# A change to a kernel

A Trainium2 kernel in raw Bass. Each change is traced through the code before it is run; then its result is given, and at the end why.

## The inputs

From the reference program:

~~~python
kernel_name = 'mk_decoder_postln_d2_seqx_r8_83b1b7'
~~~

The reference program's inputs, by name, type and shape:

~~~text
x: float32 [8, 128, 512]
ctx_4096: float32 [8, 128, 512]
L0_attn_Wq: float32 [512, 512]
L0_attn_bq: float32 [512]
L0_attn_Wk: float32 [512, 512]
L0_attn_bk: float32 [512]
L0_attn_Wv: float32 [512, 512]
L0_attn_bv: float32 [512]
L0_attn_Wo: float32 [512, 512]
L0_attn_bo: float32 [512]
L0_ffn_base_W: float32 [512, 512]
L0_ffn_gate_W: float32 [28, 512]
L0_ffn_lora_A: float32 [28, 8, 512]
L0_ffn_lora_B: float32 [28, 512, 8]
L1_attn_Wqkv: float32 [1536, 512]
L1_attn_q_ln_w: float32 [512]
L1_attn_q_ln_b: float32 [512]
L1_attn_k_ln_w: float32 [512]
L1_attn_k_ln_b: float32 [512]
L1_attn_Wout: float32 [512, 512]
L1_xattn_Wq: float32 [1536, 512]
L1_xattn_Wk: float32 [384, 512]
L1_xattn_Wv: float32 [384, 512]
L1_xattn_Wo: float32 [512, 1536]
L1_ffn_A: float32 [8, 16, 512]
L1_ffn_B: float32 [8, 512, 16]
L1_ffn_Wr: float32 [8, 512]
L1_ffn_br: float32 [8]
~~~

## The kernel

This version passes the check below. Parts that the changes do not touch are left out, as marked.

~~~python
from contextlib import ExitStack
import numpy as np
import concourse.bass as bass
from concourse import mybir
F32 = mybir.dt.float32
F32R = mybir.dt.float32r
BF16 = mybir.dt.bfloat16
ALU = mybir.AluOpType
ACT = mybir.ActivationFunctionType
AX = mybir.AxisListType.X
P = 128
B, L, D = 8, 128, 512
KT = D // P
SLOTS = 2
TRIPS = B // SLOTS
LAYERS = 6
# ... lines 17 to 32 left out
LH, LR = 8, 16
# ... lines 34 to 39 left out
def shape_constants():
# ... lines 41 to 49 left out
    ctx_even = same.copy()
# ... lines 51 to 71 left out
    for which in range(2):
# ... lines 73 to 87 left out
def nth(trip, per_trip, j, before=0):
    return trip * per_trip + (j + before)
def decoder(nc, a, out):
    A0, AC, MOE, A1, XA, FF = range(LAYERS)
    NORMED_BY_ACT = (MOE,)
    es = ExitStack()
    with es:
# ... lines 95 to 108 left out
        NL = LH * LR + LH
# ... lines 110 to 138 left out
        raw = [sb(f"raw{i}", [P, max(PIECE, KT * NL)]) for i in range(2)]
        w_al, w_bl = raw[0].rearrange("p (k n) -> p k n", k=KT), raw[1][:, 0:D]
# ... lines 141 to 144 left out
        br_row = sb("br_row", [P, LH])
        ident = sb("ident", [P, P])
# ... lines 147 to 151 left out
        half = sb("half", [P, 2])
# ... lines 153 to 157 left out
        st = [sb(f"stats{s}", [P, 176]) for s in both]
# ... lines 159 to 166 left out
        plain_hT = nc.alloc_sbuf_tensor_at("plain_hT", [P, KT, SLOTS, 2, P], F32, offset=at_hT)
        xk_split = sb("xk_split", [XD, SLOTS, 2, XT], F32R)
        bank = [[es.enter_context(nc.psum_tensor(f"bank{s}_{i}", [P, 512], F32)) for i in range(4)] for s in both]
# ... lines 170 to 173 left out
        def xb(trip, s):
            return x_all[:, trip * SLOTS + s, :]
# ... lines 176 to 204 left out
        low = [view(0, 3840 + s * P, P) for s in both]
# ... lines 206 to 215 left out
                  + [(4 * WIDE // P, j * NARROW, j, WIDE, NARROW) for j in range(4)])
        KEY_TILES = (2, 0, 1)
        def xq_of(trip, g):
            return first_xq if (trip, g) == (0, 0) else xq_parts
        def xq_banks(trip, g):
            return bank[0][2], bank[0][0] if (trip, g) == (0, 0) else bank[1][2]
        def two_heads(trip, g):
# ... lines 223 to 228 stand in the diff
        ld_w0 = [sem(f"ld_w0_{n}") for n in "vo"]
        ld_c = sem("ld_c")
        consts_ready = sem("consts_ready")
        w0_hi = sem("w0_hi")
        w0_ready = sem("w0_ready")
        raw_loaded = [sem(f"raw_loaded{i}") for i in range(2)]
        w_split = sem("w_split")
# ... lines 236 to 303 left out
        mixedT_psum = sem("mixedT_psum")
        mixedT_ready = sem("mixedT_ready")
        inner_hi = per_slot("inner_hi")
        low_ready = sem("low_ready")
        cross_added = sem("cross_added")
        ff_psum = sem("ff_psum")
        ff_added = sem("ff_added")
        ff_var = sem("ff_var")
        ff_rstd = sem("ff_rstd")
        ff_ready = sem("ff_ready")
# ... lines 314 to 346 left out
        QKBN, QKMV, QKRSTD = slice(12, 24), slice(24, 28), slice(28, 30)
# ... lines 348 to 353 left out
        def ff_slots(trip):
            return (LAGBN, LAGMV, LAGRSTD, LAGSHIFT) if trip + 1 < TRIPS else (BN, MV, RSTD, SHIFT)
        def seq(trip, y, j=1):
            return nth(trip, 1, j, {A0: 0, MOE: 1, A1: 2, XA: 3}[y] * TRIPS)
        def branched(trip, y, j=1):
# ... lines 359 to 417 left out
        def row_of(trip, s, per=1, j=1):
            return nth(trip * SLOTS + s, per, j)
        def mix(trip, s, y):
            return row_of(trip + (TRIPS if y == FF else 0), s)
# ... lines 422 to 449 left out
        def pieces_from_A1():
            xo = all_tiles("w_xo", AT_XO, NXO, D)
            n = NXG // P
            return (all_tiles("w_xv", AT_XV, KT, NKV) + columns_of_xq(1) + xo[0:n] + columns_of_xq(2) + xo[n:2 * n]
                    + columns_of_xq(3) + xo[2 * n:]
                    + [(a["w_al"].rearrange("p k n -> p (k n)"), KT * NL, P, AT_AL, KT * NL)] + all_tiles("w_bl", AT_BL, 1, D))
# ... lines 456 to 458 left out
        def halves(pieces, p):
            _, n, parts, at, span = pieces[p]
# ... lines 461 to 465 left out
        def _(sp):
            def row(src, b):
                return src[bass.ds(b, 1)].rearrange("b p d -> (b p) d")
            def load_x(b):
                sp.dma_start(x_all[:, b, :], row(a["x"], b)).then_inc((*x_loaded, x_third)[b] if b < RING else x_rest, 16)
            def fetch(pieces, trip, per_trip, before, which):
                for p, (src, n, parts, _, _) in list(enumerate(pieces))[which]:
                    sp.wait_ge(w_split, nth(trip, per_trip, FREE + p - 1, before))
                    sp.dma_start(raw[p % 2][0:parts, 0:n], src).then_inc(raw_loaded[p % 2], 16)
            def load_context(src, b, s):
                sp.dma_start(cin[s][:, :], row(src, b)).then_inc(c_loaded[s], 16)
# ... lines 477 to 483 stand in the diff
            for i, n in enumerate("qk"):
                for k in range(KT):
                    at = slice(k * D, (k + 1) * D)
                    sp.dma_start(raw_w0(i)[:, at], a["w0_" + n][:, at]).then_inc(ld_w0_tiles[i][k], 16)
                sp.dma_start(by_column[i], a["b" + n].partition_broadcast(P)).then_inc(ld_c, 16)
            sp.dma_start(small[:, :], a["small"]).then_inc(ld_c, 16)
            sp.dma_start(causal, a["masks"][:, P:]).then_inc(ld_c, 16)
            load_x(1)
            sp.dma_start(raw_w0(2), a["w0_v"]).then_inc(ld_w0[0], 16)
            sp.dma_start(bv_row, a["bv"].partition_broadcast(P)).then_inc(ld_rows, 16)
            load_x(2)
            sp.dma_start(bo_row, a["bo"].partition_broadcast(P)).then_inc(ld_rows, 16)
            sp.dma_start(br_row[:, :], a["br"].partition_broadcast(P)).then_inc(ld_rows, 16)
            def rows_of_maxima(l, b):
                sp.wait_ge(max_rows, batch(l, b))
                for e in range(2):
                    at = HD * (1 - e)
                    sp.dma_start(qk[b % RING][at:P:PAD, e, :, :], nmT[b % 2][e * H // 2:(e + 1) * H // 2, :]).then_inc(max_loaded[b % 2], 16)
            def extra_rows(l, b):
                sp.wait_ge(qk_rows, batch(l, b, 2, 2))
                for e in range(2):
                    if (l, b, e) != (0, 0, 0):
                        for g in range(GROUPS):
                            at = g * PAD + HD * (1 - e) + 1
                            sp.dma_start(qk[b % RING][at:at + 4, e:e + 3:2, :, :], a["extra"][l, e, g]).then_inc(extra_loaded[b % 2], 16)
            def self_attention(l):
# ... lines 510 to 512 left out
                for i in range(FIRST, LAST):
# ... lines 514 to 516 left out
                    if l == 0 and i == STEPS * B - 2:
                        sp.wait_ge(exp_ready, step(0, STEPS * (B - 2) - 1, 2))
                        sp.dma_start(table[:, :], a["dft"]).then_inc(ld_c, 16)
# ... lines 520 to 527 left out
                    if l == 0 and of_step(i, "kT") == 0:
                        fetch(pieces(0), 0, 2, before, slice(0, 2))
                        sp.dma_start(raw_w0(3), a["w0_o"]).then_inc(ld_w0[1], 16)
# ... lines 531 to 535 left out
            def swapped_rows(b):
                r = SPEC_AT[b]
                if b == 0:
                    for e in range(2):
                        sp.wait_ge(max_loaded[e], 16 * B)
                sp.wait_ge(ctxf_ready, 2 * b + 1)
                sp.dma_start(spec[b][1][1:P // 2, :], spec[b][0][P // 2 + 1:P, :]).then_inc(even_swapped[r], 16)
                sp.dma_start(spec[b][1][P // 2 + 1:P, :], spec[b][0][1:P // 2, :]).then_inc(even_swapped[r], 16)
                sp.wait_ge(ctxf_ready, 2 * b + 2)
                sp.dma_start(spec[b][3][0:P // 2, :], spec[b][2][P // 2:P, :]).then_inc(odd_swapped[r], 16)
                sp.dma_start(spec[b][3][P // 2:P, :], spec[b][2][0:P // 2, :]).then_inc(odd_swapped[r], 16)
            pieces = pieces_during_AC()
            fetch(pieces, 0, 0, PIECES_A0, slice(0, 2))
            for b in range(B):
                swapped_rows(b)
                sp.wait_ge(ctx_psum, 2 * b + 2)
# ... lines 552 to 570 left out
            for s in both:
                sp.wait_ge(stored[s], 16 * TRIPS)
        @block.tensor
        def _(pe):
            mm = nc.tensor.matmul
            def mm3(dst, lhs, rhs, start, stop):
                mm(dst, lhs[1], rhs[0], start=start, stop=False)
                mm(dst, lhs[0], rhs[1], start=False, stop=False)
                return mm(dst, lhs[0], rhs[0], start=False, stop=stop)
# ... lines 580 to 584 left out
            def x_to_features(trip, s, y, b):
                if y == MOE:
                    pe.wait_ge(mixture_ready, trip * SLOTS + s + 1)
                else:
                    pe.wait_ge(x_ready[s], seq(trip, {XA: A1, FF: XA}[y]))
                for m in range(KT):
                    ins = nc.tensor.transpose(bank[s][b][:, m * P:(m + 1) * P], xb(trip, s)[:, m * P:(m + 1) * P], ident[:, :])
# ... lines 592 to 610 left out
            def x_rows_turned(l, b):
# ... lines 612 to 623 left out
                for m in range(KT):
                    ins = nc.tensor.transpose(m_bank[u % 2][:, m * P:(m + 1) * P], x_all[:, b, m * P:(m + 1) * P], ident[:, :])
# ... lines 626 to 638 left out
            def rows_turned(l, i, b):
# ... lines 640 to 642 left out
                for m in range(KT):
                    ins = nc.tensor.transpose(m_bank[u % 2][:, m * P:(m + 1) * P], tok[i][:, m * P:(m + 1) * P], ident[:, :])
                ins.then_inc(m_full[u % 2], 1)
            def maxima_turned(l, b):
# ... lines 647 to 649 left out
                nc.tensor.transpose(m_bank[u % 2][:, 0:P], nm[b % 2], ident[:, :]).then_inc(m_full[u % 2], 1)
            def hide_later(banks, turned_over, order):
                for n in range(2):
                    for g in order:
                        at = slice(g * PAD, (g + 1) * PAD)
                        ins = mm(tiles(banks[n][:, :])[at, :, at], ident16[at, at],
# ... lines 656 to 658 left out
            def scores(l, i):
# ... lines 660 to 673 left out
                for m in range(KT):
                    at = slice(m * P, (m + 1) * P)
                    if scored(i):
                        for n in range(2):
                            g = slice((2 * rows + n) * PAD, (2 * rows + n + 1) * PAD)
                            ins = mm(s_bank[n][:, at], qk[b % RING][g, e, m, :], qk[b % RING][g, 2 + e, m, :], start=m == 0, stop=True,
                                     skip_group_check=True)
                    if scored(j):
                        for n in range(2):
                            g = slice((2 * rows_c + n) * PAD, (2 * rows_c + n + 1) * PAD)
                            ins = mm(t_bank[n][:, at], qk[c % RING][g, 2 + f, m, :], qk[c % RING][g, f, m, :], start=m == 0, stop=True,
# ... lines 685 to 690 left out
            def weigh_values(l, b, e):
# ... lines 692 to 694 left out
                for m in range(KT):
                    for g in range(GROUPS):
                        h = HT * m + 2 * g + e
                        ins = mm(r_bank[e][g * PAD:(g + 1) * PAD, m * P:(m + 1) * P], vv[b % 2][:, h * PAD:(h + 1) * PAD],
# ... lines 699 to 736 left out
            def x_spectrum(b):
# ... lines 738 to 743 left out
                mm(bank[0][2][:, :], DX, x_all[:, b, :], start=True, stop=True).then_inc(xf_psum, 1)
            def even_spectrum(b):
# ... lines 746 to 748 left out
                mm(bank[0][0][:, :], DC, cin[b % 2][:, :], start=True, stop=True).then_inc(ctx_psum, 1)
            def odd_spectrum(b):
                pe.wait_ge(xf_ready, b + 1)
                mm(bank[0][2][:, :], DO, cin[b % 2][:, :], start=True, stop=True).then_inc(ctx_psum, 1)
            def correlation(b):
# ... lines 754 to 760 left out
                for m in range(KT):
                    at = slice(m * P, (m + 1) * P)
                    mm(corr_bank[b][:, at], pr[b][0][:, at], I1, start=True, stop=False)
                    ins = mm(corr_bank[b][:, at], pr[b][1][:, at], I2, start=False, stop=True)
                ins.then_inc(corr_psum, 1)
            def lag_weights_to_lags(b):
# ... lines 767 to 774 left out
                for m in range(KT):
                    ins = nc.tensor.transpose(lag_bank[b][1][:, m * P:(m + 1) * P], lage[b % 2][:, m * P:(m + 1) * P], ident[:, :])
                ins.then_inc(lagwT_psum, 1)
            def lag_spectrum(b):
# ... lines 779 to 781 left out
                for i, t in enumerate((DX, DL)):
                    mm(lag_bank[b][i][:, :], t, lagv[b % 2], start=True, stop=True).then_inc(lagf_psum, 1)
            def shifted_sum(b):
# ... lines 785 to 790 left out
                for i, t in enumerate((E1, E2, O1, O2)):
                    if i % 2 == 0:
                        pe.wait_ge(shift_ready, 2 * b + i // 2 + 1)
                    ins = mm(m_bank[b % 2][:, :], t, shifted[b][i], start=i == 0, stop=i == 3)
# ... lines 795 to 822 left out
            def gated_to_rank(trip, s):
                pe.wait_ge(mixed_ready, mix(trip, s, MOE))
                n = GH * ER
                for i in range(2):
                    ins = nc.tensor.transpose(bank[s][2][0:n, i * P:(i + 1) * P], hg[s][:, i * n:(i + 1) * n], ident[:, :])
                ins.then_inc(mixedT_psum, 1)
# ... lines 829 to 847 left out
            def cross_kept_values(trip, s, n):
# ... lines 849 to 852 left out
                elif trip > 0:
                    pe.wait_ge(cross_added, row_of(trip - 1, s))
# ... lines 855 to 862 left out
            def cross_q(trip, g, tiles_of_q=range(XG - 1)):
                for j in tiles_of_q:
                    if j == 0:
# ... lines 866 to 868 left out
                        if trip > 1 and g == 0:
                            pe.wait_ge(ff_added, row_of(trip - 2, 1))
# ... lines 871 to 890 left out
            def cross_probsT(trip, s, g):
                for i in range(2):
                    pe.wait_ge(xpn_ready[s], nth(trip, 2 * XKV, 2 * g + i + 1))
                    for j in range(4):
                        at = (4 * i + j) * P
                        ins = nc.tensor.transpose(bank[s][i][:, j * P:(j + 1) * P], xp[s][:, at:at + P], ident[:, :])
                    ins.then_inc(xpT_psum[s], 1)
            def cross_values(trip, s, g):
# ... lines 899 to 901 left out
                for tile in range(XG * XD // P):
                    for t in range(2):
                        for _, row, j, first, n in [at for at in places if at[0] == tile]:
                            ins = mm(bank[s][0][row:row + n, tile * P:(tile + 1) * P],
# ... lines 906 to 912 left out
                for m in range(n):
                    ins = mm3(bank[s][3][:, :], (hTh[:, m, s, 0, :], hTl[:, m, s, 0, :]), pair(w_xo, ALL, g * n + m),
                              g == 0 and m == 0, g == XKV - 1 and m == n - 1)
                if g == XKV - 1:
                    ins.then_inc(branch_psum[s], 1)
            def routes_and_low(trip, s):
                pe.wait_ge(xT_hi[s], turned(trip, FF))
# ... lines 920 to 935 stand in the diff
            for i in range(FIRST, DRAIN):
                attention_step(0, i)
            maxima_turned(0, B - 1)
            scores(0, DRAIN)
            x_spectrum(0)
            even_spectrum(0)
            odd_spectrum(0)
# ... lines 943 to 1006 left out
            for m in range(KT):
                ins = nc.tensor.transpose(bank[0][0][:, m * P:(m + 1) * P], xb(0, 1)[:, m * P:(m + 1) * P], ident[:, :])
# ... lines 1009 to 1026 left out
            for trip in range(TRIPS):
                more, behind = trip + 1 < TRIPS, trip > 0
                if behind:
# ... lines 1030 to 1032 left out
                if behind:
                    cross_kept_values(trip, 1, 1)
                cross_kept_values(trip, 0, 1)
                for g in range(XKV):
# ... lines 1037 to 1039 left out
                    elif behind:
                        each(routes_and_low, trip - 1)
                    if g > 0:
                        each(cross_out, trip, g - 1)
                    if g + 2 == XKV and behind:
                        pe.wait_ge(xq_ready, nth(trip, XKV, XKV))
                        each(x_to_features, trip - 1, FF, 2)
                    each(cross_probsT, trip, g)
                    each(cross_values, trip, g)
                if behind:
                    each(low_to_rank, trip - 1)
# ... lines 1051 to 1065 stand in the diff
            heads_out(TRIPS - 1, 1)
        @block.scalar
        def _(act):
            av = nc.scalar.activation
            copy = nc.scalar.copy
            def xT_split(trip, s, y, b):
                act.wait_ge(xT_psum[s], turned(trip, y))
                copy(hTh[:, :, s, 1, :], tiles(bank[s][b][:, :])).then_inc(xT_hi[s], 1)
            def xT_copied(trip, s, b):
                act.wait_ge(xT_psum[s], turned(trip, FF))
                copy(plain_hT[:, :, s, 1, :], tiles(bank[s][b][:, :])).then_inc(xT_hi[s], 1)
            def norm_x(trip, s):
                act.wait_ge(ln_rstd[s], normed(trip, MOE, 2))
                av(xb(trip, s), xb(trip, s), ACT.Identity, bias=st[s][:, SHIFT], scale=st[s][:, RSTD]).then_inc(x_ready[s], 1)
            def split_hi(pieces, p, trip, per_trip, done):
                src, hi, _ = halves(pieces, p)
                act.wait_ge(raw_loaded[p % 2], loaded_piece(p, trip, per_trip, done))
                copy(hi, src).then_inc(w_hi, 1)
            def close_layer(trip):
                each(norm_x, trip)
            def x_rows_split(l, b):
                u = m_uses[l, "x", b]
                act.wait_ge(m_full[u % 2], u // 2 + 1)
                copy(x_place(l, b)[0], tiles(m_bank[u % 2][:, :])).then_inc(x_rows_hi, 1)
            def first_tiles(i):
                for k in range(KT):
                    act.wait_ge(ld_w0_tiles[i][k], 16)
                    copy(w_qkv0[i][0][:, k], tiles(raw_w0(i))[:, k]).then_inc(w0_hi, 1)
            def first_weights(i):
                act.wait_ge(ld_w0[i - 2], 16)
                for e in range(2):
                    copy(half_w0(i, 0, e), raw_half(i, e)).then_inc(w0_hi, 1)
# ... lines 1098 to 1120 left out
            def maxima_rows(l, b):
# ... lines 1122 to 1125 left out
                copy(nmT[b % 2], m_bank[u % 2][0:H, 0:P]).then_inc(max_rows, 1)
# ... lines 1127 to 1135 left out
            def o_split(l, b):
# ... lines 1137 to 1139 left out
                copy(hTh[:, :, O_AT[0], O_AT[1], :], tiles(o_sum)).then_inc(o_hi, 1)
# ... lines 1141 to 1161 left out
            def x_spectrum(b):
# ... lines 1163 to 1165 left out
                copy(xf[b % 2][:, :], bank[0][2][:, :]).then_inc(xf_ready, 1)
            def context_spectrum(b, i):
# ... lines 1168 to 1175 left out
                copy(spec[b][2 * i], bank[0][2 * i][:, :]).then_inc(ctxf_ready, 1)
# ... lines 1177 to 1193 left out
            def lag_weightsT(b):
                act.wait_ge(lagwT_psum, b + 1)
                copy(lagv[b % 2], lag_bank[b][1][:, :]).then_inc(lagwT_ready, 1)
            def lag_spectrum(b):
                for i in range(2):
# ... lines 1199 to 1201 left out
                    copy(lagf[i][:, :], lag_bank[b][i][:, :]).then_inc(lagf_ready, 1)
# ... lines 1203 to 1224 left out
            def gated_split(trip, s):
                act.wait_ge(mixedT_psum, mix(trip, s, MOE))
                copy(hTh[0:GH * ER, 0:2, s, 0, :], tiles(bank[s][2][0:GH * ER, 0:2 * P], 2)).then_inc(inner_hi[s], 1)
            def context_split(trip, s):
                act.wait_ge(c_loaded[s], nth(trip, 16, 16, 16 * TRIPS))
                act.wait_ge(branch_psum[s], branched(trip, XA, 0))
                if trip > 1:
                    act.wait_ge(ff_psum, row_of(trip - 2, s))
# ... lines 1233 to 1237 left out
                copy(hTh[:, :, s, 0, :], tiles(cin[s][:, :])).then_inc(inner_hi[s], 1)
            def cross_keys(trip):
                for n_done, i in enumerate(KEY_TILES):
                    act.wait_ge(xk_psum, nth(trip, NKV // P, n_done + 1))
                    for tile, row, g, first, n in places:
                        for s in both:
                            if tile == i:
                                ins = copy(xkT[s][first:first + n, g * XT:(g + 1) * XT],
# ... lines 1246 to 1249 left out
            def cross_kept_values(trip, s, n):
# ... lines 1251 to 1255 left out
                copy(xv[s][:, t * NKV:(t + 1) * NKV], bank_of_xv(trip, s, n)[:, 0:NKV]).then_inc(xv_ready[s], 1)
            def cross_q(trip, g):
# ... lines 1258 to 1261 left out
                copy(hi[:, 0:2, :, :], two_heads(trip, g)[0:XD])
                for j in range(2):
                    copy(fourth[j * NARROW:(j + 1) * NARROW], two_heads(trip, g)[XD:P, j])
                act.wait_ge(xq_psum, n + 2)
                copy(fourth[2 * NARROW:XD], third_head(trip, g)[XD:P]).then_inc(xq_fourth, 1)
                copy(hi[:, 2, :, :], third_head(trip, g)[0:XD])
                act.wait_ge(xq_fourth, nth(trip, XKV, g + 1))
                copy(hi[:, 3, :, :], fourth).then_inc(xq_hi, 1)
            def cross_split(trip, s, g):
# ... lines 1271 to 1273 left out
                copy(xks[s][0], xkT[s][:, g * XT:(g + 1) * XT]).then_inc(xk_hi[s], 1)
# ... lines 1275 to 1284 left out
                    ins.then_inc(xp_ready[s], 1)
            def cross_heads(trip, s, g):
                act.wait_ge(xo_psum[s], nth(trip, XKV, g + 1))
                n = XG * XD // P
                copy(hTh[:, 0:n, s, 0, :], tiles(bank[s][0][:, 0:XG * XD], n)).then_inc(xo_hi[s], 1)
            def route_exp(trip, s):
                act.wait_ge(mixmax_ready, mix(trip, s, FF))
                av(st[s][:, EIGHT], st[s][:, EIGHT], ACT.Exp, bias=st[s][:, ONE_A], scale=1.0,
# ... lines 1293 to 1299 stand in the diff
                av(xb(trip, s), xb(trip, s), ACT.Identity, bias=st[s][:, shift], scale=st[s][:, rs]).then_inc(ff_ready, 1)
            def each(step, trip, *args):
                for s in both:
                    step(trip, s, *args)
            x_rows_split(0, 0)
            for i in range(2):
                first_tiles(i)
            for i in range(FIRST, DRAIN + 1):
# ... lines 1308 to 1368 left out
            copy(hTh[:, :, 1, 1, :], tiles(bank[0][0][:, :])).then_inc(xT_hi[1], 1)
# ... lines 1370 to 1381 left out
            for trip in range(TRIPS):
                more, behind = trip + 1 < TRIPS, trip > 0
                if behind:
# ... lines 1385 to 1388 left out
                if behind:
                    cross_kept_values(trip, 1, 1)
                cross_kept_values(trip, 0, 1)
                if trip > 1:
                    each(ff_norm, trip - 2)
                for g in range(XKV):
# ... lines 1395 to 1397 left out
                    elif behind:
                        each(route_exp, trip - 1)
                    for s in both:
                        if g + 1 < XKV:
                            cross_split(trip, s, g + 1)
                        if g + 2 == XKV and behind and s == 0:
                            each(xT_copied, trip - 1, 2)
                        cross_heads(trip, s, g)
                if behind:
                    each(low_copied, trip - 1)
                if more:
                    each(xT_split, trip + 1, XA, 1)
            xT_copied(TRIPS - 1, 0, 1)
            route_exp(TRIPS - 1, 0)
            xT_copied(TRIPS - 1, 1, 1)
            low_copied(TRIPS - 1, 0)
            route_exp(TRIPS - 1, 1)
# ... lines 1415 to 1421 stand in the diff
            for i in range(FREE):
                nc.gpsimd.memset(raw[i][:, 0:1], 0.0).then_inc(w_split, 1)
            for i in range(2):
                nc.gpsimd.memset(nm[i], 0.0).then_inc(consts_ready, 1)
            pool_taken = [0]
            def steps_done(ins):
                pool_taken[0] += 1
                ins.then_inc(pool_step, 1)
                pool.wait_ge(pool_step, pool_taken[0])
# ... lines 1431 to 1436 left out
            def add_bias(b):
                u = m_uses[0, "x", b]
                pool.wait_ge(m_full[u % 2], u // 2 + 1)
                nc.gpsimd.tensor_tensor(x_all[:, b, :], x_all[:, b, :], bo_row, ALU.add).then_inc(x_biased, 1)
            def qk_tables():
                for i in range(2):
                    for e in range(2):
                        own, aug = row_scale[:, 2 * i + e:2 * i + e + 1], row_shift[:, 2 * i + e:2 * i + e + 1]
                        nc.gpsimd.tensor_scalar(qk_scale[:, i, e, :], norm_w[:, i, :], own, None, ALU.mult).then_inc(consts_ready, 1)
                        nc.gpsimd.tensor_scalar(qk_shift[:, i, e, :], norm_b[:, i, :], own, aug, ALU.mult, ALU.add).then_inc(consts_ready, 1)
            def token_rstd(i, b):
                pool.wait_ge(tok_var, batch(0, b, 2, i + 1))
                rs = st[b % 2][:, QKRSTD.start + i:QKRSTD.start + i + 1]
                mv = st[b % 2][:, QKMV.start + 2 * i:QKMV.start + 2 * i + 2]
                nc.gpsimd.tensor_tensor(rs, mv[:, 1:2], half[:, 0:1], ALU.pow).then_inc(tok_rstd, 1)
            def o_rest(l, b):
                pool.wait_ge(o_hi, batch(l, b))
                nc.gpsimd.tensor_tensor(hTl[:, :, O_AT[0], O_AT[1], :], tiles(o_sum), f32(hTh[:, :, O_AT[0], O_AT[1], :]), ALU.subtract
                                        ).then_inc(o_ready, 1)
            def norm_rows(y, b):
                s, trip = b % 2, b // 2
                pool.wait_ge(ln_var[s], seq(trip, y))
                steps_done(nc.gpsimd.tensor_tensor(st[s][:, RSTD], st[s][:, MV][:, 1:2], half[:, 0:1], ALU.pow))
                nc.gpsimd.tensor_scalar(x_all[:, b, :], x_all[:, b, :], st[s][:, MV][:, 0:1], st[s][:, RSTD], ALU.subtract, ALU.mult
# ... lines 1461 to 1487 left out
            def rstd(y, trip, s):
                pool.wait_ge(ln_var[s], seq(trip, y))
                nc.gpsimd.tensor_tensor(st[s][:, RSTD], st[s][:, MV][:, 1:2], half[:, 0:1], ALU.pow
                                        ).then_inc(ln_rstd[s], 1)
                if y in NORMED_BY_ACT:
                    pool.wait_ge(ln_rstd[s], normed(trip, y, 1))
                    hold()
                    nc.gpsimd.tensor_scalar(st[s][:, SHIFT], st[s][:, MV][:, 0:1], st[s][:, RSTD], -1.0, ALU.mult, ALU.mult
                                            ).then_inc(ln_rstd[s], 1)
            def ff_rows(trip, s):
                pool.wait_ge(ff_var, row_of(trip, s))
                _, mv, rs, shift = ff_slots(trip)
                nc.gpsimd.tensor_tensor(st[s][:, rs], st[s][:, mv][:, 1:2], half[:, 0:1], ALU.pow).then_inc(ff_rstd, 1)
                pool.wait_ge(ff_rstd, row_of(trip, s, 2, 1))
# ... lines 1502 to 1507 stand in the diff
                nc.gpsimd.tensor_tensor(lo, src, f32(hi), ALU.subtract).then_inc(w_split, 1)
            def split(pieces, p, trip, per_trip, before, alone):
                src, hi, lo = halves(pieces, p)
                pool.wait_ge(raw_loaded[p % 2], loaded_piece(p, trip, per_trip, before))
                hold()
                nc.gpsimd.tensor_copy(hi, src).then_inc(w_hi_rest, 1)
                pool.wait_ge(w_hi_rest, nth(trip, per_trip, p + 1, alone))
                nc.gpsimd.tensor_tensor(lo, src, f32(hi), ALU.subtract).then_inc(w_split, 1)
            def each(step, *args):
                for s in both:
                    step(*args, s) if step is rstd else step(args[0], s, *args[1:])
# ... lines 1519 to 1553 left out
            def cross_products(b):
# ... lines 1555 to 1565 left out
                nc.gpsimd.tensor_tensor(pr[b][0], xf[b % 2][:, :], spec[b][0], ALU.mult)
                nc.gpsimd.tensor_tensor(pr[b][1], xf[b % 2][:, :], spec[b][1], ALU.mult).then_inc(cross_ready, 1)
            def shift_products(b):
                for i in range(2):
# ... lines 1570 to 1579 left out
                    nc.gpsimd.tensor_tensor(shifted[b][2 * i], lagf[i][:, :], spec[b][2 * i], ALU.mult)
                    nc.gpsimd.tensor_tensor(shifted[b][2 * i + 1], lagf[i][:, :], spec[b][2 * i + 1], ALU.mult
                                            ).then_inc(shift_ready, 1)
            def rstd_mixture(b):
                s = b % 2
                pool.wait_ge(mixture_var, b + 1)
                nc.gpsimd.tensor_tensor(st[s][:, LAGRSTD], st[s][:, LAGMV][:, 1:2], half[:, 0:1], ALU.pow).then_inc(mixture_rstd, 1)
                pool.wait_ge(mixture_rstd, 2 * b + 1)
                nc.gpsimd.tensor_scalar(st[s][:, LAGSHIFT], st[s][:, LAGMV][:, 0:1], st[s][:, LAGRSTD], -1.0, ALU.mult, ALU.mult
# ... lines 1589 to 1648 left out
            norm_rows(A1, B - 2)
            for p in range(2 * KT, 2 * KT + XG * XD // P):
                split(rest, p, 0, 0, PIECES_XV, PIECES_ALONE)
            norm_rows(A1, B - 1)
            for p in range(2 * KT + XG * XD // P, len(rest) - 2):
                split(rest, p, 0, 0, PIECES_XV, PIECES_ALONE)
            for trip in range(TRIPS):
                if 0 < trip < TRIPS - 1:
# ... lines 1657 to 1663 stand in the diff
            taken = [0]
            sums_step = {}
            sums_of_heads = scratch[:, :].rearrange("p (e c) -> p e c", e=2)
            def steps_done(y, trip, ins):
                taken[0] += 1
                ins.then_inc(dve_step, 1)
                dve.wait_ge(dve_step, taken[0])
            def hold():
                dve.nop(nofuse=True)
            def xT_split(trip, s, y, b):
                dve.wait_ge(xT_hi[s], turned(trip, y))
                v.tensor_tensor(hTl[:, :, s, 1, :], tiles(bank[s][b][:, :]), f32(hTh[:, :, s, 1, :]), ALU.subtract
                                ).then_inc(xT_ready[s], 1)
            def x_rows_rest(l, b):
# ... lines 1678 to 1680 left out
                v.tensor_tensor(lo, tiles(m_bank[u % 2][:, :]), f32(hi), ALU.subtract).then_inc(x_rows, 1)
            def first_tiles(i):
                for k in range(KT):
                    dve.wait_ge(w0_hi, KT * i + k + 1)
                    v.tensor_tensor(w_qkv0[i][1][:, k], tiles(raw_w0(i))[:, k], f32(w_qkv0[i][0][:, k]), ALU.subtract).then_inc(w0_ready, 1)
            def first_weights(i):
                for e in range(2):
                    dve.wait_ge(w0_hi, W0_TILES + 2 * (i - 2) + e + 1)
                    v.tensor_tensor(half_w0(i, 1, e), raw_half(i, e), f32(half_w0(i, 0, e)), ALU.subtract).then_inc(w0_ready, 1)
            def tables():
                v.tensor_copy(ident16[:, :], ident[:, :]).then_inc(tables_ready, 1)
                v.tensor_copy(causal16[:, :, :], causal.rearrange("p (a t) -> p a t", a=2)).then_inc(tables_ready, 1)
            def values(l, b):
# ... lines 1694 to 1701 left out
                for e in range(2):
                    src = every_other(m_bank[u % 2][:, :], e)
                    if l == 0:
                        ins = v.tensor_tensor(values_of(b % 2, e), src, every_other(bv_row, e), ALU.add)
# ... lines 1706 to 1708 left out
            def biased(i, b):
# ... lines 1710 to 1713 left out
                v.tensor_tensor(tok[i], m_bank[u % 2][:, :], by_column[i], ALU.add).then_inc(tok_ready, 1)
# ... lines 1715 to 1720 left out
            def token_moments(i, b):
                bn = st[b % 2][:, QKBN.start + 6 * i:QKBN.start + 6 * i + 6]
                mv = st[b % 2][:, QKMV.start + 2 * i:QKMV.start + 2 * i + 2]
                dve.wait_ge(tok_raw, batch(0, b, 2, i + 1))
                steps_done(A1, 0, v.bn_stats(bn, tok[i]))
                steps_done(A1, 0, v.bn_aggr(mv, bn))
                v.tensor_scalar(mv[:, 1:2], mv[:, 1:2], EPS, None, ALU.add).then_inc(tok_var, 1)
            def token_norm(i, b):
                rs = st[b % 2][:, QKRSTD.start + i:QKRSTD.start + i + 1]
                mv = st[b % 2][:, QKMV.start + 2 * i:QKMV.start + 2 * i + 2]
                dve.wait_ge(tok_rstd, batch(0, b, 2, i + 1))
                v.tensor_scalar(tok[i], tok[i], mv[:, 0:1], rs, ALU.subtract, ALU.mult).then_inc(tok_ready, 1)
# ... lines 1733 to 1751 left out
            def weighed(l, b):
                dve.wait_ge(dve_step, sums_step[l, b])
                for e in range(2):
                    by_head = lambda ap: ap.rearrange("p (c x) -> p c x", x=PAD)[:, :, e * HD:(e + 1) * HD]
                    steps_done(A0, 0, v.tensor_tensor(by_head(oT), by_head(turnedR[:, e * 512:(e + 1) * 512]),
                                                      sums_of_heads[:, e, :].unsqueeze(2).broadcast_to([P, 512 // PAD, HD]), ALU.mult))
# ... lines 1758 to 1760 left out
            def add_branch(l, b):
# ... lines 1762 to 1765 left out
                v.tensor_tensor(x_all[:, b, :], m_bank[u % 2][:, :], x_all[:, b, :], ALU.add).then_inc(branch_added, 1)
            def row_moments(l, b):
                s = b % 2
                dve.wait_ge(branch_added, batch(l, b))
                steps_done(A0, 0, v.bn_stats(st[s][:, BN], x_all[:, b, :]))
                steps_done(A0, 0, v.bn_aggr(st[s][:, MV], st[s][:, BN]))
                var = st[s][:, MV][:, 1:2]
                v.tensor_scalar(var, var, EPS, None, ALU.add).then_inc(ln_var[s], 1)
# ... lines 1774 to 1803 left out
            def residual(trip, s):
                dve.wait_ge(branch_psum[s], branched(trip, MOE))
                steps_done(MOE, trip, v.tensor_tensor(xb(trip, s), bank[s][3][:, :], xb(trip, s), ALU.add))
                moments(MOE, trip, s)
            def cross_add(trip, s):
                dve.wait_ge(branch_psum[s], branched(trip, XA))
                v.tensor_tensor(xb(trip, s), bank[s][3][:, :], xb(trip, s), ALU.add).then_inc(cross_added, 1)
            def cross_moments(trip, s):
                dve.wait_ge(cross_added, row_of(trip, s))
                moments(XA, trip, s)
            def moments(y, trip, s):
                steps_done(y, trip, v.bn_stats(st[s][:, BN], xb(trip, s)))
                hold()
                steps_done(y, trip, v.bn_aggr(st[s][:, MV], st[s][:, BN]))
                var = st[s][:, MV][:, 1:2]
                v.tensor_scalar(var, var, EPS, None, ALU.add).then_inc(ln_var[s], 1)
            def top_lags(b):
# ... lines 1821 to 1832 left out
                steps_done(AC, 0, ins)
                v.tensor_scalar(st[s][:, LAGNEG], m8[:, :, 0], -1.0, None, ALU.mult)
# ... lines 1835 to 1840 left out
                steps_done(AC, 0, ins)
                steps_done(AC, 0, v.tensor_copy(lag2[s][:, :, 0:TOPK - 8], n8[:, :, 0:TOPK - 8]))
                for m in range(KT):
                    ins = v.match_replace(lagv[s][:, m * P:(m + 1) * P], lag2[s][:, m, :], lagv[s][:, m * P:(m + 1) * P], GONE)
                steps_done(AC, 0, ins)
            def lag_sums(b):
                s = b % 2
                dve.wait_ge(lagexp_ready, b + 1)
                for m in range(KT):
                    at = slice(m * P, (m + 1) * P)
                    ins = v.scalar_tensor_tensor(out=lage[s][:, at], in0=lagv[s][:, at], scalar=PICKED, in1=lage[s][:, at],
                                                 op0=ALU.is_le, op1=ALU.mult,
                                                 accum_out=st[s][:, LAGSUM.start + m:LAGSUM.start + m + 1])
                steps_done(AC, 0, ins)
                v.reciprocal(st[s][:, LAGSUM], st[s][:, LAGSUM]).then_inc(lagsum_ready, 1)
            def add_mixture(b):
                s = b % 2
                dve.wait_ge(mixture_psum, b + 1)
                v.tensor_tensor(x_all[:, b, :], m_bank[b % 2][:, :], x_all[:, b, :], ALU.add).then_inc(mixture_added, 1)
# ... lines 1860 to 1862 left out
                steps_done(AC, 0, v.bn_stats(st[s][:, LAGBN], x_all[:, b, :]))
                steps_done(AC, 0, v.bn_aggr(st[s][:, LAGMV], st[s][:, LAGBN]))
                var = st[s][:, LAGMV][:, 1:2]
                v.tensor_scalar(var, var, EPS, None, ALU.add).then_inc(mixture_var, 1)
# ... lines 1867 to 1871 left out
            def top_gates(trip, s):
                dve.wait_ge(mix_psum, mix(trip, s, MOE))
                logits = gates[s][:, 0, :]
                steps_done(MOE, trip, v.tensor_copy(logits[:, 0:NE], bank[s][0][:, 0:NE]))
                hold()
                steps_done(MOE, trip, v.max(st[s][:, TOP2], logits))
                v.tensor_scalar(st[s][:, ONE_A], st[s][:, TOP2][:, 0:1], -1.0, None, ALU.mult).then_inc(mixmax_ready, 1)
                steps_done(MOE, trip, v.tensor_copy(gate2[s][:, 0:2], st[s][:, TOP2][:, 0:2]))
                hold()
                steps_done(MOE, trip, v.match_replace(gates[s][:, 1, :], gate2[s][:, :], logits, GONE))
            def gated(trip, s):
                dve.wait_ge(mixexp_ready, mix(trip, s, MOE))
                e = gates[s][:, 2, 0:NE]
                steps_done(MOE, trip, v.scalar_tensor_tensor(out=e, in0=gates[s][:, 1, 0:NE], scalar=PICKED, in1=e,
                                                             op0=ALU.is_le, op1=ALU.mult, accum_out=st[s][:, ONE_B]))
                steps_done(MOE, trip, v.reciprocal(st[s][:, ONE_C], st[s][:, ONE_B]))
                steps_done(MOE, trip, v.tensor_scalar(e, e, st[s][:, ONE_C], 16.0 / ER, ALU.mult, ALU.mult))
                v.tensor_tensor(hg[s].rearrange("p (e r) -> p e r", e=NE), bank[s][0][:, NE:NG].rearrange("p (e r) -> p e r", e=NE),
                                e.unsqueeze(2).broadcast_to([P, NE, ER]), ALU.mult).then_inc(mixed_ready, 1)
            def gated_split(trip, s):
                dve.wait_ge(inner_hi[s], inner(trip, MOE))
                n = GH * ER
                v.tensor_tensor(hTl[0:n, 0:2, s, 0, :], tiles(bank[s][2][0:n, 0:2 * P], 2), f32(hTh[0:n, 0:2, s, 0, :]),
                                ALU.subtract).then_inc(mixedT_ready, 1)
            def context_split(trip, s):
                dve.wait_ge(inner_hi[s], inner(trip, XA))
                v.tensor_tensor(hTl[:, :, s, 0, :], tiles(cin[s][:, :]), f32(hTh[:, :, s, 0, :]), ALU.subtract
                                ).then_inc(cT_ready[s], 1)
            def cross_q(trip, g):
# ... lines 1901 to 1905 left out
                v.tensor_tensor(lo[:, 0:2, :, :], two_heads(trip, g)[0:XD], f32(hi[:, 0:2, :, :]), ALU.subtract)
                v.tensor_tensor(lo[:, 2, :, :], third_head(trip, g)[0:XD], f32(hi[:, 2, :, :]), ALU.subtract)
                v.tensor_tensor(lo[:, 3, :, :], fourth, f32(hi[:, 3, :, :]), ALU.subtract).then_inc(xq_ready, 1)
            def cross_split(trip, s, g):
                dve.wait_ge(xk_hi[s], nth(trip, XKV, g + 1))
                v.tensor_tensor(xks[s][1], xkT[s][:, g * XT:(g + 1) * XT], f32(xks[s][0]), ALU.subtract).then_inc(xks_ready[s], 1)
            def cross_max(trip, s, g):
                for i in range(2):
                    dve.wait_ge(xs_psum[s], nth(trip, 2 * XKV, 2 * g + i + 1))
                    r = st[s][:, ROWMAX.start + 2 * i:ROWMAX.start + 2 * i + 2]
                    steps_done(XA, trip, v.tensor_reduce(r, bank[s][i][:, :].rearrange("p (h t) -> p h t", h=2), AX, ALU.max))
                    v.tensor_scalar(st[s][:, NEGMAX.start + 2 * i:NEGMAX.start + 2 * i + 2], r, -(XD ** -0.5), None, ALU.mult
# ... lines 1918 to 1922 left out
            def cross_norm(trip, s, g):
                for i in range(2):
                    dve.wait_ge(xp_ready[s], nth(trip, 2 * XKV, 2 * g + i + 1))
                    sums = st[s][:, ROWSUM.start + 2 * i:ROWSUM.start + 2 * i + 2]
                    steps_done(XA, trip, v.reciprocal(sums, sums))
                    for j in range(2):
                        block = xp[s][:, (2 * i + j) * XT:(2 * i + j + 1) * XT]
                        ins = v.tensor_scalar(block, block, sums[:, j:j + 1], None, ALU.mult)
                    ins.then_inc(xpn_ready[s], 1)
            def cross_heads(trip, s, g):
                dve.wait_ge(xo_hi[s], nth(trip, XKV, g + 1))
                n = XG * XD // P
                v.tensor_tensor(hTl[:, 0:n, s, 0, :], tiles(bank[s][0][:, 0:XG * XD], n), f32(hTh[:, 0:n, s, 0, :]), ALU.subtract
                                ).then_inc(xo_ready[s], 1)
# ... lines 1937 to 1943 stand in the diff
                dve.wait_ge(mixexp_ready, mix(trip, s, FF))
# ... lines 1945 to 1955 stand in the diff
                steps_done(FF, trip, v.bn_stats(st[s][:, bn], xb(trip, s)))
                steps_done(FF, trip, v.bn_aggr(st[s][:, mv], st[s][:, bn]))
                var = st[s][:, mv][:, 1:2]
                v.tensor_scalar(var, var, EPS, None, ALU.add).then_inc(ff_var, 1)
# ... lines 1960 to 1965 stand in the diff
                                ).then_inc(x_ready[s], 1)
            def close_layer(trip):
                each(residual, trip)
            x_rows_rest(0, 0)
            for i in range(2):
                first_tiles(i)
            dve.wait_ge(x_loaded[0], 32)
# ... lines 1973 to 2026 left out
            v.tensor_tensor(hTl[:, :, 1, 1, :], tiles(bank[0][0][:, :]), f32(hTh[:, :, 1, 1, :]), ALU.subtract).then_inc(xT_ready[1], 1)
# ... lines 2028 to 2040 left out
            for trip in range(TRIPS):
                more, behind = trip + 1 < TRIPS, trip > 0
                if behind:
                    each(context_split, trip)
                    each(norm_x_of_cross, trip - 1)
                    cross_q(trip, 0)
                each(cross_split, trip, 0)
                for g in range(XKV):
                    each(cross_max, trip, g)
                    if g + 1 == XKV and behind:
                        each(routes, trip - 1)
# ... lines 2052 to 2058 left out
                    if g + 1 == XKV and behind:
                        each(routed, trip - 1)
# ... lines 2061 to 2063 left out
                        cross_heads(trip, s, g)
                if more:
                    each(xT_split, trip + 1, XA, 1)
                    if behind:
                        each(ff_add, trip - 1)
                    each(cross_add, trip)
                    if behind:
                        each(ff_moments, trip - 1)
# ... lines 2072 to 2093 stand in the diff
def kernel(**inputs):
    import concourse.bacc as bacc
    from concourse.bass_utils import run_bass_kernel_spmd
    i = {k: np.asarray(v) for k, v in inputs.items()}
    consts = shape_constants()
    turned = i["ctx_4096"].transpose(0, 2, 1).reshape(B, KT, P, L).transpose(0, 2, 1, 3).reshape(B, P, D)
    lora_a = i["L0_ffn_lora_A"].reshape(NE * ER, D)
# ... lines 2101 to 2105 left out
    arrays = {
# ... lines 2107 to 2117 left out
        "w_al": features_first(np.concatenate([i["L1_ffn_A"].reshape(LH * LR, D), i["L1_ffn_Wr"]], 0)),
        "w_bl": i["L1_ffn_B"].transpose(0, 2, 1).reshape(LH * LR, 1, D),
# ... lines 2120 to 2131 left out
~~~

## The check

Each version is built for the chip and then run in the instruction-level simulator with its race detector on. The run must end, and the outputs must be finite and agree with the reference within bounds. A version can fail by a data race, a semaphore race, a deadlock, NaN or inf, wrong values, a read of memory that it has not written, or a refusal by the build. The simulator fills memory that was never written with NaN and refuses most reads of bytes that still belong to an earlier tile. The race detector takes semaphore waits and drains, with what follows from them, as order. Queue order serves between TensorE's matmuls and transposes, except in the row-tile case below; on another engine it does not order a compute instruction's write after an earlier compute instruction's read, whatever the distance. It also counts as data races, when nothing orders them, two engines on one PSUM bank and 32-partition quadrant, reads included; two matmuls from different row tiles of one tiling mode into one bank and quadrant; and two Pool instructions in which different Q7 cores both read or both write the same 16 partitions, the cores being counted from each operand's start partition. A wait on an engine's compute instruction covers its earlier compute instructions. Most reads of SBUF or PSUM bytes last written under another tensor's name are refused, padding included.

## Change 1, to the kernel above

~~~diff
--- before.py
+++ after.py
@@ -223,6 +223,8 @@
             return xq_banks(trip, g)[0][:, :].rearrange("p (j s t) -> p j s t", j=2, s=SLOTS)
         def third_head(trip, g):
             return xq_banks(trip, g)[1][:, 0:XT].rearrange("p (s t) -> p s t", s=SLOTS)
+        def ff_bank(trip, s):
+            return bank[s][2] if trip + 1 < TRIPS else bank[s][0]
         def bank_of_xv(trip, s, n):
             return bank[1][0] if (trip, s, n) == (0, 1, 0) else bank[s][3]
         ld_w0_tiles = [[sem(f"ld_w0_{n}{k}") for k in range(KT)] for n in "qk"]
@@ -477,7 +479,10 @@
             def context_used(trip, s):
                 sp.wait_ge(cT_ready[s], one_of(trip))
             def store(trip, s):
-                sp.wait_ge(ff_ready, row_of(trip, s))
+                if (trip, s) == (TRIPS - 1, 1):
+                    sp.wait_ge(ff_added, row_of(trip, s) + 1)
+                else:
+                    sp.wait_ge(ff_ready, row_of(trip, s))
                 sp.dma_start(row(out, trip * SLOTS + s), xb(trip, s)).then_inc(stored[s], 16)
             load_x(0)
             sp.dma_start(ident[:, :], a["masks"][:, 0:P]).then_inc(x_loaded[0], 16)
@@ -920,16 +925,16 @@
                 if trip == 0:
                     pe.wait_ge(raw_loaded[0], loaded_piece(PIECES_REST, 0, 0, PIECES_XV))
                 for k in range(KT):
-                    ins = mm(bank[s][2][:, 0:NL], plain_hT[:, k, s, 1, :], w_al[:, k, :], start=k == 0, stop=k == KT - 1)
+                    ins = mm(ff_bank(trip, s)[:, 0:NL], plain_hT[:, k, s, 1, :], w_al[:, k, :], start=k == 0, stop=k == KT - 1)
                 ins.then_inc(mix_psum, 1)
             def low_to_rank(trip, s):
                 pe.wait_ge(mixed_ready, mix(trip, s, FF))
-                nc.tensor.transpose(bank[s][2][:, 0:P], low[s], ident[:, :]).then_inc(mixedT_psum, 1)
+                nc.tensor.transpose(ff_bank(trip, s)[:, 0:P], low[s], ident[:, :]).then_inc(mixedT_psum, 1)
             def heads_out(trip, s):
                 pe.wait_ge(low_ready, row_of(trip, s))
                 if trip == 0:
                     pe.wait_ge(raw_loaded[1], loaded_piece(PIECES_REST + 1, 0, 0, PIECES_XV))
-                mm(bank[s][2][:, :], plain_hT[:, KT - 1, s, 0, :], w_bl, start=True, stop=True).then_inc(ff_psum, 1)
+                mm(ff_bank(trip, s)[:, :], plain_hT[:, KT - 1, s, 0, :], w_bl, start=True, stop=True).then_inc(ff_psum, 1)
             def each(step, trip, *args):
                 for s in both:
                     step(trip, s, *args)
@@ -1051,15 +1056,14 @@
                 if more:
                     each(x_to_features, trip + 1, XA, 1)
                 cross_out(trip, 0, XKV - 1)
-                if behind:
+                if more and behind:
                     each(heads_out, trip - 1)
                 cross_out(trip, 1, XKV - 1)
+            each(heads_out, TRIPS - 2)
             x_to_features(TRIPS - 1, 0, FF, 1)
-            pe.wait_ge(ff_added, row_of(TRIPS - 2, 0))
             routes_and_low(TRIPS - 1, 0)
             x_to_features(TRIPS - 1, 1, FF, 1)
             low_to_rank(TRIPS - 1, 0)
-            pe.wait_ge(ff_added, row_of(TRIPS - 2, 1))
             routes_and_low(TRIPS - 1, 1)
             heads_out(TRIPS - 1, 0)
             low_to_rank(TRIPS - 1, 1)
@@ -1293,7 +1297,7 @@
                    accum_out=st[s][:, ONE_B]).then_inc(mixexp_ready, 1)
             def low_copied(trip, s):
                 act.wait_ge(mixedT_psum, mix(trip, s, FF))
-                copy(plain_hT[:, KT - 1, s, 0, :], bank[s][2][:, 0:P]).then_inc(low_ready, 1)
+                copy(plain_hT[:, KT - 1, s, 0, :], ff_bank(trip, s)[:, 0:P]).then_inc(low_ready, 1)
             def ff_norm(trip, s):
                 act.wait_ge(ff_rstd, row_of(trip, s, 2, 2))
                 _, _, rs, shift = ff_slots(trip)
@@ -1415,7 +1419,7 @@
             ff_norm(TRIPS - 2, 0)
             low_copied(TRIPS - 1, 1)
             ff_norm(TRIPS - 2, 1)
-            each(ff_norm, TRIPS - 1)
+            ff_norm(TRIPS - 1, 0)
         @block.gpsimd
         def _(pool):
             nc.gpsimd.memset(half[:, :], -0.5).then_inc(consts_ready, 1)
@@ -1502,6 +1506,10 @@
                 hold()
                 nc.gpsimd.tensor_scalar(st[s][:, shift], st[s][:, mv][:, 0:1], st[s][:, rs], -1.0, ALU.mult, ALU.mult
                                         ).then_inc(ff_rstd, 1)
+            def ff_last(trip, s):
+                pool.wait_ge(ff_var, row_of(trip, s))
+                _, mv, rs, _ = ff_slots(trip)
+                nc.gpsimd.tensor_tensor(st[s][:, rs], st[s][:, mv][:, 1:2], half[:, 0:1], ALU.pow).then_inc(ff_rstd, 1)
             def split_lo(pieces, p, trip, per_trip, done):
                 src, hi, lo = halves(pieces, p)
                 pool.wait_ge(w_hi, nth(trip, per_trip, p + 1, done))
@@ -1657,7 +1665,8 @@
                     each(ff_rows, trip - 1)
                 each(rstd, XA, trip)
             each(ff_rows, TRIPS - 2)
-            each(ff_rows, TRIPS - 1)
+            ff_rows(TRIPS - 1, 0)
+            ff_last(TRIPS - 1, 1)
         @block.vector
         def _(dve):
             v = nc.vector
@@ -1937,7 +1946,7 @@
             def routes(trip, s):
                 dve.wait_ge(mix_psum, mix(trip, s, FF))
                 e = st[s][:, EIGHT]
-                steps_done(FF, trip, v.tensor_tensor(e, bank[s][2][:, LH * LR:NL], br_row[:, :], ALU.add))
+                steps_done(FF, trip, v.tensor_tensor(e, ff_bank(trip, s)[:, LH * LR:NL], br_row[:, :], ALU.add))
                 steps_done(FF, trip, v.tensor_reduce(st[s][:, ONE_C], e, AX, ALU.max))
                 v.tensor_scalar(st[s][:, ONE_A], st[s][:, ONE_C], -1.0, None, ALU.mult).then_inc(mixmax_ready, 1)
             def routed(trip, s):
@@ -1945,11 +1954,12 @@
                 e = st[s][:, EIGHT]
                 steps_done(FF, trip, v.reciprocal(st[s][:, ONE_C], st[s][:, ONE_B]))
                 steps_done(FF, trip, v.tensor_scalar(e, e, st[s][:, ONE_C], LH * 32.0 / LR, ALU.mult, ALU.mult))
-                v.tensor_tensor(low[s].rearrange("p (h r) -> p h r", h=LH), bank[s][2][:, 0:LH * LR].rearrange("p (h r) -> p h r", h=LH),
+                v.tensor_tensor(low[s].rearrange("p (h r) -> p h r", h=LH),
+                                ff_bank(trip, s)[:, 0:LH * LR].rearrange("p (h r) -> p h r", h=LH),
                                 e.unsqueeze(2).broadcast_to([P, LH, LR]), ALU.mult).then_inc(mixed_ready, 1)
             def ff_add(trip, s):
                 dve.wait_ge(ff_psum, row_of(trip, s))
-                v.tensor_tensor(xb(trip, s), bank[s][2][:, :], xb(trip, s), ALU.add).then_inc(ff_added, 1)
+                v.tensor_tensor(xb(trip, s), ff_bank(trip, s)[:, :], xb(trip, s), ALU.add).then_inc(ff_added, 1)
             def ff_moments(trip, s):
                 dve.wait_ge(ff_added, row_of(trip, s))
                 bn, mv, _, _ = ff_slots(trip)
@@ -1960,6 +1970,10 @@
             def each(step, trip, *args):
                 for s in both:
                     step(trip, s, *args)
+            def last_norm(trip, s):
+                _, mv, rs, _ = ff_slots(trip)
+                dve.wait_ge(ff_rstd, row_of(trip, s, 2, 1))
+                v.tensor_scalar(xb(trip, s), xb(trip, s), st[s][:, mv][:, 0:1], st[s][:, rs], ALU.subtract, ALU.mult).then_inc(ff_added, 1)
             def norm_x_of_cross(trip, s):
                 dve.wait_ge(ln_rstd[s], normed(trip, XA, 1))
                 v.tensor_scalar(xb(trip, s), xb(trip, s), st[s][:, MV][:, 0:1], st[s][:, RSTD], ALU.subtract, ALU.mult
@@ -2072,22 +2086,23 @@
                     each(cross_moments, trip)
             cross_add(TRIPS - 1, 0)
             cross_moments(TRIPS - 1, 0)
+            cross_add(TRIPS - 1, 1)
+            norm_x_of_cross(TRIPS - 1, 0)
+            cross_moments(TRIPS - 1, 1)
             ff_add(TRIPS - 2, 0)
-            norm_x_of_cross(TRIPS - 1, 0)
+            norm_x_of_cross(TRIPS - 1, 1)
+            routes(TRIPS - 1, 0)
             ff_add(TRIPS - 2, 1)
-            cross_add(TRIPS - 1, 1)
-            cross_moments(TRIPS - 1, 1)
-            routes(TRIPS - 1, 0)
-            norm_x_of_cross(TRIPS - 1, 1)
             routed(TRIPS - 1, 0)
             ff_moments(TRIPS - 2, 0)
             routes(TRIPS - 1, 1)
+            ff_moments(TRIPS - 2, 1)
+            routed(TRIPS - 1, 1)
             ff_add(TRIPS - 1, 0)
-            routed(TRIPS - 1, 1)
-            ff_moments(TRIPS - 2, 1)
             ff_moments(TRIPS - 1, 0)
             ff_add(TRIPS - 1, 1)
             ff_moments(TRIPS - 1, 1)
+            last_norm(TRIPS - 1, 1)
 def features_first(w):
     n, k = w.shape
     return np.ascontiguousarray(w.T.reshape(k // P, P, n).transpose(1, 0, 2))
~~~

### Trace

1. The hunks in order.
 - `ff_bank(trip, s)`: new, `bank[s][2]` for trips 0 to 2 and `bank[s][0]` for trip 3 (TRIPS = 8 // 2 = 4).
 - `store`: for (3, 1) waits on `ff_added` instead of `ff_ready`.
 - PE `routes_and_low`, `low_to_rank`, `heads_out`: use `ff_bank`.
 - PE tail: `heads_out` of trip 2 leaves the loop body for the tail, and two `ff_added` waits go.
 - ACT: `low_copied` uses `ff_bank`; `ff_norm(3, 1)` is removed.
 - Pool: `ff_last`, one `pow`, replaces `ff_rows(3, 1)`.
 - DVE: `routes`, `routed`, `ff_add` use `ff_bank`; `last_norm` is new; the tail is reordered.

2. Semaphore `ff_added`. `row_of(trip, s)` is trip*2 + s + 1. The printed `ff_add` calls run (0,0), (0,1), (1,0), (1,1) in the loop, then (2,0), (2,1), (3,0), (3,1) in the tail: values 1 to 8. `last_norm` adds the ninth. The store waits for `row_of(3, 1) + 1` = 9, so only after `last_norm`. All increments come from DVE, so 9 cannot be met by other increments. `cross_q` waits at most for `row_of(1, 1)` = 4.

3. Semaphore `ff_rstd`. `ff_rows` gives two per row: (2,0) 9 and 10, (2,1) 11 and 12, (3,0) 13 and 14. `ff_last(3, 1)` gives 15. `last_norm` waits for `row_of(3, 1, 2, 1)` = 7*2 + 1 = 15, which matches. ACT's `ff_norm(3, 0)` waits for 14. Is a sixteenth expected anywhere? Its only printed user was `ff_norm(3, 1)`, now gone. Likewise `ff_ready` ends at 7, and the wait for 8 was the store that now takes the other branch.

4. `last_norm` operands. x, mean and RSTD are SBUF fp32; both pointer scalars are fp32, the form of `norm_x_of_cross`. `ff_slots(3)` is (BN, MV, RSTD, SHIFT) because trip + 1 is 4. Mean comes from `bn_aggr` under `steps_done`, which waits on `dve_step`. RSTD is written by `ff_last` after `ff_var` reaches 8, which `ff_moments(3, 1)` raises last. The Pool write over the RSTD that `norm_x_of_cross(3, 1)` read is also behind that wait, which covers earlier DVE work. (x − mean)·rstd equals the removed Identity activation with shift −mean·rstd. The in-place write of x follows a `bn_stats` that `steps_done` waited for. This path closes.

5. Bank reuse: can `routes_and_low(3, 0)` write `bank[0][0]` while an earlier reader is there? The last trip-3 tenants are the `cross_values` sums, read by ACT (`xo_hi`) and DVE `cross_heads` (`xo_ready[0]`). DVE's later chain is: `branch_psum` → `cross_add(3, 0)` → moments → `ln_rstd` → `norm_x_of_cross(3, 0)` → `x_ready[0]`. PE waits on that in `x_to_features(3, 0, FF, 1)`. A wait on a DVE instruction covers its earlier ones, `cross_heads` included; DVE's `cross_heads` itself waited for ACT's `xo_hi`. So both readers are behind PE. For `bank[1][0]` the same chain runs through `norm_x_of_cross(3, 1)` and `x_ready[1]`. The `cross_values` matmuls ended before that chain too. Closed for both slots.

6. Within trip 3 on `bank[0][0]`: the matmul raises `mix_psum`; `routes` and `routed` read; `mixed_ready` precedes the `low_to_rank` transpose; `mixedT_psum` precedes ACT's copy; `low_ready` precedes `heads_out`; `ff_psum` precedes `ff_add`. Each handover is waited. Slot 1 uses a different bank. `NL` = 8*16 + 8 = 136 columns fit 512, and `start=k == 0` resets the accumulation bits; the Trainium skill's PSUM page says `first_mm` clears the whole bank in the written quadrants, and no other group is open there now.

7. The removed `ff_added` waits guarded `bank[s][2]` between `ff_add(2, s)` and `routes_and_low(3, s)`. Does anything in trip 3's tail still write `bank[s][2]`? `x_to_features(3, s, FF, 1)` writes `bank[s][1]`, the rest `bank[s][0]`. Only `heads_out(2, s)` writes there, after `low_ready`, which ACT's read of the old contents raises. Closed.

8. `heads_out(2)` moved later. In trips 1 and 2, `more and behind` still issues `heads_out(0)` and `heads_out(1)`; trip 0 has none; the tail issues trip 2's, so `ff_psum` remains ordered 1 to 8. Its operand `plain_hT[:, 3, s, 0, :]` must survive: `low_copied(3, 0)` overwrites it, but waits for `mixedT_psum` from a PE instruction after `heads_out(2, 0)`; the skill's TensorE page says matmuls complete in program order. The last `cross_heads` copies lie before `low_copied(2)` on ACT. `low[s]` is rewritten by `routed(3, s)` only after `mix_psum` of a PE instruction after `low_to_rank(2, s)`.

9. DVE tail, as a possible deadlock. `cross_add(3, 0)`, its moments, and `cross_add(3, 1)` need only `cross_out`, which PE issues before `heads_out(2)`. `norm_x_of_cross(3, 0)` needs Pool's `rstd(XA, 3, 0)`, issued before slot 1's. `cross_moments(3, 1)` feeds `rstd` for slot 1, before `norm_x_of_cross(3, 1)`. `ff_add(2, 0)` needs `heads_out(2, 0)`, free of x. `routes(3, 0)` needs PE's matmul and ACT's `xT_copied(3, 0, 1)`, issued ahead. `ff_add(2, 1)` is ready.

10. `routed(3, 0)` needs `route_exp(3, 0)`. `routes(3, 1)` needs PE past `low_to_rank(3, 0)`, which `routed(3, 0)` released. ACT order after that: `low_copied(3, 0)`, `route_exp(3, 1)`, `ff_norm(2, 0)`, `low_copied(3, 1)`, `ff_norm(2, 1)`, `ff_norm(3, 0)`. `routed(3, 1)` needs `route_exp(3, 1)`. `ff_norm(2, 0)` needs Pool after `ff_var` 5, already given by `ff_moments(2, 0)`; `ff_moments(2, 1)` gives 6. `ff_add(3, 0)` needs `heads_out(3, 0)`, which needs only `low_copied(3, 0)`. No cycle.

11. Counts against reordering: `mix_psum`, `mixmax_ready`, `mixexp_ready`, `mixed_ready` still go (2,0), (2,1), (3,0), (3,1). `ff_var` goes 5, 6, 7, 8. Statistics: `ff_moments(2, s)` uses the LAG slots, apart from the BN and MV of `cross_moments(3, s)`. MV of trip 3 is rewritten by `ff_moments(3, s)` only after `ff_psum`, a chain that began with `x_ready[s]` from the reading instruction, so the same-engine write after read is ordered.

12. Weighing. The riskiest access is `routes_and_low(3, s)` entering `bank[s][0]`; the `x_ready[s]` wait in `x_to_features` closes it. The store's 9 and the 15 on `ff_rstd` agree with their producers. The hidden SP lines around the final stores are not printed, but nothing shown conflicts with them. The expectation is that the run ends with correct outputs.

Verdict before the run: it passes the check (chance of passing: 90 in 100).

### Result

The version passed the check. It also gave the right result on a Trainium2 chip.

## Why change 1 passed

A near version failed with a semaphore race:

~~~text
SemaphoreRace: DVE (I-13154) increments semaphore 216:ff_ready from 7 to 8 and is not ordered after SP (I-544)'s wait for it >= 6, which can be met by Activation (I-9754) (incremented it to 6) and also by this update: on hardware the wait may pass after either.
~~~

From that version to this one:

~~~diff
--- before.py
+++ after.py
@@ -480,5 +480,8 @@
                 sp.wait_ge(cT_ready[s], one_of(trip))
             def store(trip, s):
-                sp.wait_ge(ff_ready, row_of(trip, s))
+                if (trip, s) == (TRIPS - 1, 1):
+                    sp.wait_ge(ff_added, row_of(trip, s) + 1)
+                else:
+                    sp.wait_ge(ff_ready, row_of(trip, s))
                 sp.dma_start(row(out, trip * SLOTS + s), xb(trip, s)).then_inc(stored[s], 16)
             load_x(0)
@@ -1971,5 +1974,5 @@
                 _, mv, rs, _ = ff_slots(trip)
                 dve.wait_ge(ff_rstd, row_of(trip, s, 2, 1))
-                v.tensor_scalar(xb(trip, s), xb(trip, s), st[s][:, mv][:, 0:1], st[s][:, rs], ALU.subtract, ALU.mult).then_inc(ff_ready, 1)
+                v.tensor_scalar(xb(trip, s), xb(trip, s), st[s][:, mv][:, 0:1], st[s][:, rs], ALU.subtract, ALU.mult).then_inc(ff_added, 1)
             def norm_x_of_cross(trip, s):
                 dve.wait_ge(ln_rstd[s], normed(trip, XA, 1))
~~~

The easiest place to break was the completion count that releases the output stores. Row (2, 1) is stored after `sp.wait_ge(ff_ready, row_of(trip, s))`, a wait for 6. In the passing version the printed increments of `ff_ready` come only from ACT's `ff_norm`: (2, 1) makes 6 and (3, 0) makes 7.

The near version ended `last_norm` with `.then_inc(ff_ready, 1)`, so DVE added the eighth. `last_norm` waits only on `ff_rstd` from Pool, and nothing orders it after ACT's `ff_norm(2, 1)` or after SP's wait. ACT issues `ff_norm(2, 0)` before `low_copied(3, 1)`, which DVE's last row needs, but `ff_norm(2, 1)` only after it. So DVE's increment could bring the count from 5 to 6 with row (2, 1) not yet normalised. The message says this: the wait for 6 "can be met by Activation (I-9754)" and "also by this update".

Now `last_norm` increments `ff_added`, which only DVE raises, in order: eight `ff_add` steps, then the ninth. The store waits for `row_of(3, 1) + 1` = 9. The rule, from the message and the check: a wait must not be satisfiable by an increment that it did not count and that is ordered neither after the wait nor after the increments that the wait counted.

The trace in hindsight. The forecast was right. Step 2 decided it: all nine `ff_added` increments come from DVE, so 9 means `last_norm` has finished. Step 3 adds that `ff_ready` ends at 7 and the wait for 8 is gone. The trace did not say what sharing `ff_ready` between ACT and DVE would have cost, though its facts rule it out here. Step 12 left the SP lines around the final stores open, and step 5 leaned on partly unprinted `cross_out` and `cross_values` lines; the simulator's pass covers both for this program, and the chip gave the right result in the run reported.

To carry over. When the last step of a chain moves to another engine, check whether its increment joins a semaphore that a different engine raises, and whether an earlier, lower wait on it could then pass too soon. Here a semaphore raised by that engine alone, with a count only the last step reaches, closed it.
